# A change to a kernel

A Trainium2 kernel in raw Bass. Each change is traced through the code before it is run; then its result is given, and at the end why.

## The inputs

From the reference program:

~~~python
kernel_name = 'mk_adaln_ffn_d4_seqx_r8_621cd3'
~~~

The reference program's inputs, by name, type and shape:

~~~text
x: float32 [4, 256, 256]
fside_BxSxS_0: float32 [4, 256, 256]
cond_512: float32 [4, 64]
L0_cond_w: float32 [256]
L0_cond_u: float32 [256]
L0_ffn_gate_weight: float32 [128, 256]
L0_ffn_gate_up_proj: float32 [48, 192, 256]
L0_ffn_down_proj: float32 [48, 256, 96]
L0_ffn_old_to_new: int32 [128]
L1_cond_w: float32 [256]
L1_cond_u: float32 [256]
L1_ffn_router_w: float32 [8, 256]
L1_ffn_wg: float32 [8, 256, 176]
L1_ffn_wu: float32 [8, 256, 176]
L1_ffn_wd: float32 [8, 176, 256]
L1_ffn_sg: float32 [256, 352]
L1_ffn_su: float32 [256, 352]
L1_ffn_sd: float32 [352, 256]
L2_cond_w: float32 [256]
L2_cond_u: float32 [256]
L2_ffn_gate_w: float32 [14, 256]
L2_ffn_cls_w: float32 [14, 256]
L2_ffn_extra_scale: float32 [14]
L2_ffn_extra_bias: float32 [14]
L2_ffn_wg: float32 [14, 176, 256]
L2_ffn_wu: float32 [14, 176, 256]
L2_ffn_wd: float32 [14, 256, 176]
L2_ffn_sg: float32 [352, 256]
L2_ffn_su: float32 [352, 256]
L2_ffn_sd: float32 [256, 352]
L3_cond_w: float32 [256]
L3_cond_u: float32 [256]
L3_ffn_gate_weight: float32 [16, 256]
L3_ffn_fc_up_blocks_scale: float32 [16, 16, 128]
L3_ffn_fc_up_global_scale: float32 [1]
L3_ffn_fc_down_blocks_scale: float32 [16, 8, 256]
L3_ffn_fc_down_global_scale: float32 [1]
L3_ffn_fc_up_qweights: int32 [16, 256, 128]
L3_ffn_fc_down_qweights: int32 [16, 128, 256]
~~~

## The kernel

This version passes the check below. Parts that the changes do not touch are left out, as marked.

~~~python
from contextlib import ExitStack
import concourse.bass as bass
from concourse import mybir
P = 128
NB, NT, C = 4, 256, 256
TOK = NB * NT
KT = C // P
HALF = TOK // 2
TT = TOK // P
TH = TT // 2
NL = 4
TD = 64
UNITS = KT * NB
E0, KEPT, CAP, I0 = 128, 48, 96, 96
E1, I1, SH1 = 8, 176, 352
E2, I2, SH2 = 14, 176, 352
E3, I3, GROUP = 16, 128, 16
EPS = 1e-20
CH0 = KEPT * I0 // P
CH = [CH0, -(-(E1 * I1 + SH1) // P), (E2 * I2 + SH2) // P]
EG, AG, BG = 4, 32, 3
assert EG * AG == P and AG * BG == CAP and EG * I0 == BG * P
NGR = KEPT // EG
NCH = NGR * BG
NV = 5
# ... lines 26 to 32 stand in the diff
UPC = 2 * KT * P
DN0 = UPC + P
WC = DN0 + C
GW = [E0, E1, 2 * E2, E3]
G0 = [sum(GW[:l]) for l in range(NL)]
# ... lines 38 to 53 stand in the diff
U16 = mybir.dt.uint16
ALU = mybir.AluOpType
ACT = mybir.ActivationFunctionType
AX = mybir.AxisListType.X
def wait(eng, sem, value):
# ... lines 59 to 66 stand in the diff
        def sb(name, shape, dt=F32):
            return ctx.enter_context(nc.sbuf_tensor(name, shape, dt))
        def sem(name):
# ... lines 70 to 76 stand in the diff
        fwd = sb("fwd", [P, 2, 2, NT])
        bwd = sb("bwd", [P, 2, 2, NT])
        dif = sb("dif", [P, 2, 2, NT])
# ... lines 80 to 86 left out
        oscale = sb("oscale", [P, NL * UNITS])
# ... lines 88 to 90 left out
        iota_s = sb("iota_s", [P, E0])
        iota16 = sb("iota16", [P, P], BF16)
        tri16 = sb("tri16", [P, P], BF16)
        ones16 = sb("ones16", [P, P], BF16)
# ... lines 95 to 101 stand in the diff
        rcs = sb("rcs", [P, 2, E2])
        gsc = sb("gsc", [P, 2])
        ident_s = sb("ident_s", [P, P])
# ... lines 105 to 154 left out
        raw_s = sb("raw_s", [P, 2, 2 * C])
        w3o = sb("w3o", [P, 2, 2 * C])
# ... lines 157 to 175 stand in the diff
        hT_s = sb("hT_s", [P, 2, 2, P])
        sel2 = sb("sel2", [P, TT * E3], BF16)
        gk = sb("gk", [P, 2, TT])
        slot = sb("slot", [P, 2 * TT])
        bf = sb("bf", [P, 2 * TT])
        row16 = sb("row16", [P, 2 * TT], BF16)
# ... lines 182 to 196 stand in the diff
        u_ps = ctx.enter_context(nc.psum_tensor("u_ps", [P, HALF], F32))
        r_ps = ctx.enter_context(nc.psum_tensor("r_ps", [P, 512], F32))
# ... lines 199 to 204 left out
        x_ready, sig_ready, c_ready = sem("x_ready"), sem("sig_ready"), sem("c_ready")
        logits_ready, lgt, rexp, chosen2, pos2_done = (sem("logits_ready"), sem("lgt"), sem("rexp"),
                                                       sem("chosen2"), sem("pos2_done"))
# ... lines 208 to 214 stand in the diff
        xs_in = [sem(f"xs_in{i}") for i in range(XB)]
        w_in = [sem(f"w_in{i}") for i in range(WB)]
        y_out = [sem(f"y_out{i}") for i in range(OB)]
        xs_turned, xs_ready, bu_done, ba_ready, bh_ready, bd_done, o_ready = (
            sem("xs_turned"), sem("xs_ready"), sem("bu_done"), sem("ba_ready"), sem("bh_ready"),
            sem("bd_done"), sem("o_ready"))
# ... lines 221 to 257 left out
        def unit(tensor, q):
            return tensor[:, bass.ds(q, 1), :].rearrange("p a n -> p (a n)")
# ... lines 260 to 262 left out
        def _(sp):
# ... lines 264 to 286 left out
            sp.dma_start(x[:, :, :], xT.rearrange("k p n -> p k n")).then_inc(in_x, 16)
            sp.dma_start(gws[:, :, :], gwT).then_inc(in_gw, 16)
            load_group(0)
            load_group(1)
            for hf in range(2):
                sp.wait_ge(ctok_ready, 2 * hf + 2)
                sp.dma_start(ctab.rearrange("(i p) c -> p i c", p=P)[:, of_half(hf), :], ctok[:, of_half(hf), :]
                             ).then_inc(ctab_in, 16)
            def row0(layer):
                return sum(CH[:layer]) * P
            flat = wglu.rearrange("c p n -> (c p) n")
            def chunk_cols(layer, first, n):
                pieces = []
                while n:
# ... lines 301 to 303 left out
                    first, n = first + m, n - m
                return pieces
            def up_of(c, o, m):
                return wglu[c, :, 0:UPC].rearrange("p (q n) -> p q n", n=P)[:, :, o:o + m]
            def load_shared(layer):
                first = NE[layer] * I1
                wait(sp, shd_done, NSH * (layer - 1))
                at = 0
                for c, o, m in chunk_cols(layer, first, SH1):
                    sp.dma_start(wsu[:, :, at:at + m], up_of(c, o, m)).then_inc(wsh_in, 16)
                    at += m
# ... lines 315 to 347 stand in the diff
                sp.dma_start(raw_q[:, s, :], wq[e]).then_inc(q_in[s], 16)
                for k in range(KT + 1):
                    src = s_up[e, k * NG:(k + 1) * NG, :] if k < KT else s_down[e]
                    cols = slice(k * P, (k + 1) * P) if k < KT else slice(C, 2 * C)
                    n = src.shape[1]
                    sp.dma_start(raw_s[:, s, cols], src.unsqueeze(1).to_broadcast([NG, GROUP, n])
                                 ).then_inc(q_in[s], 16)
            def store_w3(e):
                sp.wait_ge(w3o_ready, e + 1)
                sp.dma_start(w3[e], w3o[:, e % 2, :]).then_inc(w3_in[e % 2], 16)
            for g in range(2, NGR):
# ... lines 359 to 365 stand in the diff
                for hf in range(2):
                    sp.wait_ge(ctok_ready, 4 * layer + 2 * hf + 2)
                    sp.dma_start(ctab.rearrange("(i p) c -> p i c", p=P)[:, of_half(hf), :],
                                 ctok2[:, of_half(hf), :]).then_inc(ctab_in, 16)
                if layer == 1:
# ... lines 371 to 388 stand in the diff
                    sp.dma_start(ysb[:, of_half(hf), :],
                                 ybuf[0:2 * TOK, :].rearrange("(i p j) c -> p i (j c)", p=P, j=2)[:, of_half(hf), :]
# ... lines 391 to 399 stand in the diff
            sp.wait_ge(out_done, 16 * len(BLOCKS))
        @block.tensor
        def _(pe):
            def logits(layer, hf):
                pe.wait_ge(c_ready, 4 * layer + 2 * hf + 2)
# ... lines 405 to 425 left out
            def wkv_sums(o):
                q, buf = UNIT0[o], o % 2
                bank = y_ps[:, buf, 1, :]
                num, den = bank[:, 0:NT], bank[:, NT:2 * NT]
                def add(dst, diagonal, src, start, stop):
                    return pe.matmul(dst, diagonal[:, :], src, start=start, stop=stop, skip_group_check=True)
# ... lines 432 to 438 stand in the diff
                add(bank, ident_s, fwd[:, buf, :, :].rearrange("p f n -> p (f n)"), False, False)
                add(bank, ident_s, bwd[:, buf, :, :].rearrange("p f n -> p (f n)"), False, True
                    ).then_inc(num_ready, 1)
            def logits0(hf):
                pe.wait_ge(c_ready, 2 * hf + 2)
                pe.wait_ge(gwp_ready, 1)
                for i in range(TT)[of_half(hf)]:
                    o = i % TH * KEPT
                    for kt in range(KT):
                        mm = pe.matmul(y_ps[:, 0, hf, o:o + KEPT], cnd[:, kt, i * P:(i + 1) * P],
                                       gwp[:, kt, :], start=kt == 0, stop=kt == KT - 1,
                                       skip_group_check=True)
                mm.then_inc(logits0_done, 1)
            def turn_c(layer, hf):
                wait(pe, ctok_ready, 4 * layer + 2 * hf)
# ... lines 454 to 468 left out
            def lists(hf):
                pe.wait_ge(AB_ready, hf + 1)
                n = BG * NV * EG
                for i in range(TT)[of_half(hf)]:
                    for g in range(NGR):
                        bank, o = (u_ps, r_ps)[g // (NGR // 2)], g % (NGR // 2) * n
                        mm = pe.matmul(bank[:, o:o + n].rearrange("p (k e) -> p k e", e=EG),
# ... lines 476 to 479 left out
                                       skip_group_check=True)
# ... lines 481 to 489 left out
            def up0(g, pair):
# ... lines 491 to 496 left out
                for e in range(2):
                    ee = 2 * pair + e
                    for q in range(2):
                        for kt in range(KT):
                            mm = pe.matmul(bank[:, e, q, :], wup[:, s, q * KT + kt, ee * I0:(ee + 1) * I0],
                                           xT_g[:, s, kt, ee, :], start=kt == 0, stop=kt == KT - 1,
                                           skip_group_check=True)
                mm.then_inc(u0_done, 1)
            def down0(g):
# ... lines 506 to 508 left out
                for b in range(BG):
                    if b == 0:
                        wait(pe, o_lo_ready, BG * g - 1)
                    if b == 2:
                        wait(pe, o_lo_ready, BG * g)
# ... lines 514 to 518 left out
            def combine(g, b, hf):
# ... lines 520 to 522 left out
                first, last = g == b == 0, g == NGR - 1 and b == BG - 1
# ... lines 524 to 529 left out
            def combined(g, b):
                for hf in range(2):
                    mm = combine(g, b, hf)
# ... lines 533 to 539 stand in the diff
                pe.matmul(r_ps[:, POS:POS + TT * n], tri16[:, :], sel2[:, 0:TT * n],
                          start=True, stop=False, skip_group_check=True)
                for d in range(1, TT + 1):
                    mm = pe.matmul(r_ps[:, POS + d * n:POS + (TT + 1) * n], ones16[:, :],
                                   sel2[:, 0:(TT + 1 - d) * n], start=False, stop=d == TT,
                                   skip_group_check=True)
                mm.then_inc(pos2_done, 1)
            def lists2(layer):
                n = BK[layer]
                pe.wait_ge(AB2_ready, layer)
                for ij in range(2 * TT):
                    mm = pe.matmul(r_ps[:, LIST:LIST + 2 * n].rearrange("p (v k) -> p v k", v=2), A2[:, ij, :],
                                   B2[:, :, ij, 0:n], start=ij == 0, stop=ij == 2 * TT - 1,
                                   skip_group_check=True)
                mm.then_inc(lists2_done, 1)
            def shared_gate(layer, k):
                j, hf = k // 2, k % 2
                gk_, m, tok = NSH * (layer - 1) + k, SHW[k // 2], slice(hf * HALF, (hf + 1) * HALF)
                if k == 0:
                    pe.wait_ge(wsh_in, 16 * SHQ[layer])
                    pe.wait_ge(ctok_ready, 4 * layer + 4)
                if k == SHEAD:
                    pe.wait_ge(bh_ready, B0[layer] + BK[layer])
                wait(pe, sha_ready, gk_)
# ... lines 564 to 567 left out
            def shared_up(layer, k):
                j, hf = k // 2, k % 2
                gk_, m, tok = NSH * (layer - 1) + k, SHW[k // 2], slice(hf * HALF, (hf + 1) * HALF)
                wait(pe, shh_ready, gk_)
# ... lines 572 to 583 left out
            def bank2(n):
                return u_ps if n % 2 == 0 else g_ps[:, 0, :]
            def block_turn(layer, b):
                n = B0[layer] + b
                pe.wait_ge(xs_in[n % XB], 16 * (n // XB + 1))
                wait(pe, xs_ready, n)
                wait(pe, bht_ready, min(n - 2, B0[layer] + BK[layer]) if b >= 2 else B0[layer])
                for kt in range(KT):
                    mm = pe.transpose(r_ps[:, kt * P:(kt + 1) * P], xs[:, n % XB, kt * P:(kt + 1) * P],
                                      ident_s[:, :])
# ... lines 594 to 618 stand in the diff
                pe.wait_ge(bh_ready, n + 1)
                pe.wait_ge(xs_ready, min(n + 3, B0[layer] + BK[layer]))
                wait(pe, bht_ready, n)
# ... lines 622 to 625 left out
                else:
                    mm = pe.transpose(r_ps[:, KT * P:(KT + 1) * P], h_s[:, n % 2, 0:P], ident_s[:, :])
# ... lines 628 to 649 stand in the diff
                return pe.value_load(be[0:1, b:b + 1], min_val=0, max_val=NE[layer] - 1)
# ... lines 651 to 696 left out
            for layer in range(1, NL):
                shared = layer < 3
                for hf in range(2):
# ... lines 700 to 715 stand in the diff
                    shared_down(layer, 2)
# ... lines 717 to 740 left out
        def _(act):
# ... lines 742 to 758 left out
            def store_c(layer, hf):
                for n in range(TH // 2):
                    act.wait_ge(ctok_turned, 4 * layer + 2 * hf + n + 1)
                    i = hf * TH + 2 * n
                    dst = (ctok2 if layer else ctok)[:, i:i + 2, :]
# ... lines 764 to 780 left out
            def bank2(n):
                return u_ps if n % 2 == 0 else g_ps[:, 0, :]
# ... lines 783 to 788 left out
            def block_act(layer, b):
# ... lines 790 to 793 left out
                act.activation(a_s[:, n % 2, 0:m], bank2(n)[:, 0:m], f).then_inc(ba_ready, 1)
            def move_h(layer, b):
                n = B0[layer] + b
                act.wait_ge(bt_done, n + 1)
                wait(act, bd_done, n - 1)
# ... lines 799 to 801 left out
            def block_out(layer, b):
                n = B0[layer] + b
                act.wait_ge(bd_done, n + 1)
                wait(act, y_out[n % OB], 16 * (n // OB))
# ... lines 806 to 814 left out
            def scale_w3(e):
                act.wait_ge(deq_ready, e + 1)
                wait(act, w3_in[e % 2], 16 * (e // 2))
                for k in range(2):
                    cols = slice(k * C, (k + 1) * C)
                    ins = act.activation(w3o[:, e % 2, cols], raw_s[:, e % 2, cols], ACT.Copy,
                                         scale=gsc[:, k:k + 1])
# ... lines 822 to 828 stand in the diff
                act.wait_ge(xg_turned, j + 1)
                if b == 0:
                    wait(act, u0_done, 2 * (g - 1))
# ... lines 832 to 834 left out
            def silu0(g, pair):
                act.wait_ge(u0_done, 2 * g + pair + 1)
                wait(act, hT_ready, 2 * g + pair - 1)
                bank = u_ps[0:I0, 0:4 * CAP].rearrange("p (e q n) -> p e q n", e=2, q=2)
                act.activation(a0[:, pair, :, :], bank[:, :, 0, :], ACT.Silu).then_inc(a0_ready, 1)
            def out_hi(g, b):
                j = g * BG + b
                act.wait_ge(d0_done, j + 2 if b == 0 else j + 1)
                wait(act, comb_done, j - BG + 1)
# ... lines 844 to 851 left out
            for hf in range(2):
                act.wait_ge(kmin_ready, hf + 1)
                act.activation(batches(ek, hf), batches(ek, hf), ACT.Exp).then_inc(ek_ready, 1)
# ... lines 855 to 880 left out
            for layer in range(1, NL):
                shared = layer < 3
# ... lines 883 to 900 left out
                for b in range(BK[layer]):
# ... lines 902 to 906 left out
                    if b:
# ... lines 908 to 914 stand in the diff
                if shared:
                    for k in range(SHEAD, NSH):
                        shared_silu(layer, k)
        @block.vector
        def _(dve):
            count = [0]
            def link(ins):
                count[0] += 1
                ins.then_inc(dve_done, 1)
                dve.wait_ge(dve_done, count[0])
# ... lines 925 to 931 left out
            def invert(o, buf, sums=None):
                dve.wait_ge(num_ready, o + 1)
                den = fwd[:, buf, 1, :]
                dve.tensor_scalar(den, den if sums is None else sums[:, NT:2 * NT], 1e-8, None, ALU.max
                                  ).then_inc(R_ready, 1)
                dve.wait_ge(R_ready, o * 3 + 1)
# ... lines 938 to 944 stand in the diff
            dve.wait_ge(in_te, 16)
            dve.tensor_reduce(tfs[:, :], te[:, :, :], AX, ALU.add).then_inc(tf_ready, 1)
            dve.wait_ge(in_fs[0], 16)
            dve.tensor_scalar(batches(ek, 0), batches(fs, 0), 30.0, None, ALU.min).then_inc(kmin_ready, 1)
# ... lines 949 to 975 left out
            def finish0(o):
                sums = y_ps[:, o % 2, 1, :]
                invert(o, o % 2, sums)
                ratio(o, UNIT0[o], o % 2, sums)
            def router0_tables():
                dve.wait_ge(in_rc, 6 * 16)
                dve.tensor_scalar(minus_s[:, :], ident_s[:, :], -1.0, None, ALU.mult).then_inc(minus_ready, 1)
# ... lines 983 to 989 left out
                dve.tensor_reduce(row1[:, :], row[:, :], AX, ALU.add)
# ... lines 991 to 997 stand in the diff
                                      ALU.mult, ALU.add)
                    ins = dve.tensor_scalar(code[:, 1, cols], iota_s[:, 0:TT], float(2 * P), None, ALU.mult)
# ... lines 1000 to 1017 left out
            def cond(layer, hf):
                for m in range(KT):
# ... lines 1020 to 1026 stand in the diff
            def add_y(layer, hf):
                if layer == 0:
# ... lines 1029 to 1042 left out
            def choose(src, n):
                order = iota_s[:, 0:n].unsqueeze(1).to_broadcast([P, TT, n])
                for j in range(2):
                    first = pick[:, j, :, 0:n]
# ... lines 1047 to 1076 left out
            def whole(dst, src, scale, shift):
                link(dve.tensor_scalar(src[1], src[0], scale, shift, ALU.mult, ALU.add))
                link(dve.tensor_scalar(src[1], src[1], MAGIC, None, ALU.add))
                return dve.tensor_scalar(dst, src[1], -MAGIC, None, ALU.add)
            def slots(layer):
                n, k = NE[layer], BK[layer]
# ... lines 1083 to 1093 stand in the diff
                link(ins)
                link(dve.tensor_reduce(slot[:, :], part[:, :, :, 0:n].rearrange("p j i e -> p (j i) e"), AX, ALU.add))
# ... lines 1096 to 1099 left out
            def slot_tables(layer):
                k = BK[layer]
                dve.tensor_tensor(A2[:, :, :], iota16[:, :].unsqueeze(1).to_broadcast([P, 2 * TT, P]),
                                  row16[:, :].unsqueeze(2).to_broadcast([P, 2 * TT, P]), ALU.is_equal)
                link(dve.tensor_tensor(O2[:, :, 0:k], iota16[:, 0:k].unsqueeze(1).to_broadcast([P, 2 * TT, k]),
                                       blk2[:, :].unsqueeze(2).to_broadcast([P, 2 * TT, k]), ALU.is_equal))
                for v in range(2):
                    ins = dve.tensor_tensor(B2[:, v, :, 0:k], O2[:, :, 0:k],
# ... lines 1108 to 1114 stand in the diff
                dve.tensor_scalar(be[:, 0:k], bef[:, 0:k], float(n - 1), None, ALU.min).then_inc(be_ready, 1)
            def read_lists2(layer):
# ... lines 1117 to 1122 left out
                dve.tensor_scalar(idx_g[:, 0:k], half_t[:, 0:k], -MAGIC, 0.0, ALU.add, ALU.max).then_inc(idxg_ready, 1)
# ... lines 1124 to 1126 left out
                dve.tensor_scalar(idx_s[:, 0:k], took[:, 0:k], -1.0, None, ALU.add).then_inc(idx2_ready, 1)
            def shared_product(layer, k):
                n, m = NSH * (layer - 1) + k, SHW[k // 2]
                dve.wait_ge(sha_ready, n + 1)
                dve.wait_ge(shu_done, n + 1)
                wait(dve, shd_done, n - 1)
                dve.tensor_tensor(h_sh[0:m, k % 2, :], act_sh[0:m, k % 2, :], g_ps[0:m, 0, :], ALU.mult
                                  ).then_inc(shh_ready, 1)
            def block_hidden(layer, b):
                n = B0[layer] + b
                wait(dve, bt_done, n - 1)
# ... lines 1138 to 1145 left out
            def unpack(e):
                s = e % 2
                dve.wait_ge(q_in[s], 16 * (2 + KT) * (e // 2 + 1))
                dve.scalar_tensor_tensor(out=raw_s[:, s, :], in0=raw_q[:, s, :], scalar=-8.0, in1=raw_s[:, s, :],
                                         op0=ALU.add, op1=ALU.mult).then_inc(deq_ready, 1)
            def wkv_part(q, ph):
                buf, dec = q % 2, decay[:, q:q + 1].to_broadcast([P, NT])
                num, den = fwd[:, buf, 0, :], fwd[:, buf, 1, :]
                both = fwd[:, buf, :, :].rearrange("p f n -> p (f n)")
# ... lines 1155 to 1161 stand in the diff
                    dve.tensor_tensor_scan(fwd[:, buf, ph, :], dec, unit(src, q % UNITS), 0.0, ALU.mult, ALU.add)
                    link(dve.tensor_tensor_scan(bwd[:, buf, ph, ::-1], dec, unit_back(src, q % UNITS), 0.0,
                                                ALU.mult, ALU.add))
                elif ph == 2:
                    link(dve.tensor_tensor(both, both, bwd[:, buf, :, :].rearrange("p f n -> p (f n)"), ALU.add))
                    link(dve.tensor_tensor(both, both, dif[:, buf, :, :].rearrange("p f n -> p (f n)"), ALU.add))
# ... lines 1168 to 1174 stand in the diff
                return dve.scalar_tensor_tensor(out=dst, in0=src, scalar=-1.0, in1=src, op0=ALU.mult,
                                                op1=ALU.max)
            def route_choose(hf):
# ... lines 1178 to 1188 left out
                dve.tensor_tensor(lg0[:, half, :], lg0[:, half, :],
                                  v8[:, half, 0:1].to_broadcast([P, TH, KEPT]), ALU.subtract).then_inc(shifted, 1)
# ... lines 1191 to 1335 left out
            for layer in range(1, NL):
# ... lines 1337 to 1363 stand in the diff
                        cond(layer + 1, hf)
# ... lines 1365 to 1371 stand in the diff
            def wkv_sum(o, buf):
                pool.wait_ge(scan_ready, o + 1)
                pool.wait_ge(dif_ready, (o - UNITS) * 2 + 2)
# ... lines 1375 to 1377 left out
                pool.wait_ge(sum_ready, o - UNITS + 1)
                pool.tensor_tensor(s, s, dif[:, buf, :, :].rearrange("p f n -> p (f n)"), ALU.add
                                   ).then_inc(num_ready, 1)
            def euk_v(o):
                if o == UNITS // 2:
                    pool.wait_ge(euk_ready, 2)
                wait(pool, num_ready, o - 1)
                pool.tensor_tensor(dif[:, o % 2, 0, :], unit(R, UNIT0[o]), unit(fs, UNIT0[o]), ALU.mult
                                   ).then_inc(eukv_ready, 1)
            def tables():
                pool.wait_ge(in_rc, 6 * 16)
                for i in range(TT):
                    ins = pool.tensor_scalar(iota_tok[:, i * P:(i + 1) * P], iota_s[:, :], float(i * P), None, ALU.add)
# ... lines 1391 to 1397 stand in the diff
            def gather(g, b):
                j = g * BG + b
                wait(pool, xg_turned, j - XG + 1)
# ... lines 1401 to 1417 left out
            for g in range(NGR):
                q = UNITS + g
                if q % UNITS == 0:
                    pool.wait_ge(euk_ready, 2 + q // UNITS)
# ... lines 1422 to 1452 left out
def constants():
    import numpy as np
    sels = []
    for n_exp, inter, shared, chunks in ((KEPT, I0, 0, CH[0]), (E1, I1, SH1, CH[1]), (E2, I2, SH2, CH[2])):
        rows = n_exp + (shared > 0)
        s = np.zeros((P, chunks * P), np.float32)
        for e in range(n_exp + (shared > 0)):
            cols = slice(e * inter, (e + 1) * inter) if e < n_exp else slice(e * inter, e * inter + shared)
# ... lines 1461 to 1468 left out
    return sels, sel3, np.eye(P, dtype=np.float32), tri, iota
# ... lines 1470 to 1489 left out
    flat = {n: a["L1_ffn_" + n].transpose(1, 0, 2).reshape(C, -1) for n in ("wg", "wu")}
# ... lines 1491 to 1525 left out
~~~

## The check

Each version is built for the chip and then run in the instruction-level simulator with its race detector on. The run must end, and the outputs must be finite and agree with the reference within bounds. A version can fail by a data race, a semaphore race, a deadlock, NaN or inf, wrong values, a read of memory that it has not written, or a refusal by the build. The simulator fills memory that was never written with NaN and refuses most reads of bytes that still belong to an earlier tile. The race detector takes semaphore waits and drains, with what follows from them, as order. Queue order serves between TensorE's matmuls and transposes, except in the row-tile case below; on another engine it does not order a compute instruction's write after an earlier compute instruction's read, whatever the distance. It also counts as data races, when nothing orders them, two engines on one PSUM bank and 32-partition quadrant, reads included; two matmuls from different row tiles of one tiling mode into one bank and quadrant; and two Pool instructions in which different Q7 cores both read or both write the same 16 partitions, the cores being counted from each operand's start partition. A wait on an engine's compute instruction covers its earlier compute instructions. Most reads of SBUF or PSUM bytes last written under another tensor's name are refused, padding included.

## Change 1, to the kernel above

~~~diff
--- before.py
+++ after.py
@@ -26,7 +26,9 @@
 MARK = -3e38
 XG = 6
 NE = [0, E1, E2, E3]
-BK = [0] + [2 * TT + n - 1 for n in NE[1:]]
+NP = [0, 1, 1, 2]
+GS = [0] + [P // k for k in NP[1:]]
+BK = [0] + [-(-(2 * TOK // GS[l] + NE[l] - 1) // NP[l]) for l in range(1, NL)]
 B0 = [sum(BK[:l]) for l in range(NL)]
 IH = I1 // 2
 KG = [0, 2 * (E1 + 1), 2 * (E2 + 1), 2 * E3]
@@ -38,16 +40,22 @@
 NG = P // GROUP
 SHW = [P, P, SH1 - 2 * P]
 NSH, SHEAD = 6, 3
-XB, OB, WB = 6, 3, 4
-RC = E2 * I2
-RBASE = [0, RC - E1 * I1, 0]
-EARLY = RBASE[1] // P
-Q0 = [0, UNITS + NGR, UNITS + NGR + 5]
-QN = [0, 5, 7]
+XB, OB, WB = 6, 3, 16
+RW = 2 * KT * E2 * I2
+UP1 = RW - 2 * KT * E1 * I1
+assert E1 * 2 * C <= UP1 and WB * 2 * C <= RW
+BM, GM = max(BK), max(k * n for k, n in zip(NP, BK))
+RL = [0, UNITS, 2 * UNITS, E2 * 2]
+assert RL[3] >= 3 * UNITS
+Q0 = [0, UNITS + NGR, UNITS + NGR + 6]
+QN = [0, 6, 6]
+DQ = [0, 10, 6]
+assert Q0[2] + QN[2] == NL * UNITS and 4 * (QN[1] - 1) <= BK[1] and 4 * (QN[2] - 1) <= BK[2]
+assert sum(DQ) == E3 and 2 * DQ[1] <= BK[1] and 2 * DQ[2] <= BK[2]
 SHQ = [0]
+NDE = UNITS
 for _l, _n in ((1, E1 * I1), (2, E2 * I2)):
     SHQ.append(SHQ[-1] + (_n + SH1 - 1) // P - _n // P + 1 + len(SHW))
-assert Q0[2] + QN[2] == NL * UNITS and 4 * QN[1] <= BK[1] and 4 * QN[2] <= BK[2]
 MAGIC = 12582912.0
 assert I1 == I2 and SH1 == SH2 and TT * max(GW[1:]) <= 224
 F32, F32R, BF16, I32 = mybir.dt.float32, mybir.dt.float32r, mybir.dt.bfloat16, mybir.dt.int32
@@ -59,8 +67,9 @@
     if not isinstance(value, int) or value > 0:
         eng.wait_ge(sem, value)
 def unpacked(layer, b):
-    e = 2 * (b // 4) + b % 4 + 2 * QN[1] * (layer - 1)
-    return e if layer < 3 and b % 4 < 2 and b < 4 * QN[layer] and e < E3 else None
+    return DQ[layer - 1] + b // 2 if layer < 3 and b % 2 == 0 and 0 <= b < 2 * DQ[layer] else None
+def at_R(q):
+    return RL[q // UNITS] + q % UNITS
 def build(nc, xT, fT, cond, wu, o2n_row, o2n_col, gwT, rconst, gscale, wglu, wq, s_up, s_down, sel3,
           ident, tri, iota, out):
     with ExitStack() as ctx:
@@ -70,7 +79,7 @@
             return ctx.enter_context(nc.semaphore(name))
         x = sb("x", [P, KT, TOK])
         cnd = sb("cnd", [P, KT, TOK])
-        R = sb("R", [P, NL * UNITS, NT])
+        R = sb("R", [P, RL[3] + UNITS, NT])
         fs = sb("fs", [P, UNITS, NT])
         ek = sb("ek", [P, UNITS, NT])
         ekv = sb("ekv", [P, UNITS, NT])
@@ -95,7 +104,7 @@
         ones_f = sb("ones_f", [P, E3])
         row1 = sb("row1", [P, 1])
         scrap = sb("scrap", [P, 1])
-        spare = sb("spare", [P, BK[3]])
+        spare = sb("spare", [P, BM])
         code = sb("code", [P, 2, 2 * TT], BF16)
         wsu = sb("wsu", [P, 2 * KT, SH1])
         wsd = sb("wsd", [P, len(SHW), C])
@@ -157,19 +166,16 @@
         with ExitStack() as tables:
             def sbt(name, shape, dt=F32):
                 return tables.enter_context(nc.sbuf_tensor(name, shape, dt))
-            less = sbt("less", [P, BK[3], E3])
+            less = sbt("less", [P, GM, E3])
             A2 = sbt("A2", [P, 2 * TT, P], BF16)
-            O2 = sbt("O2", [P, 2 * TT, BK[3]], BF16)
-            B2 = sbt("B2", [P, 2, 2 * TT, BK[3]], BF16)
+            O2 = sbt("O2", [P, 2 * TT, BM], BF16)
+            B2 = sbt("B2", [P, 2, 2 * TT, BM], BF16)
             lg = sbt("lg", [P, TT, 3 * E3])
             ex = sbt("ex", [P, TT, 2 * E3])
             pick = sbt("pick", [P, 2, TT, E3])
             part = sbt("part", [P, 2, TT, E3])
-        wr = sb("wr", [P, WB, 2 * C])
+        o_s = sb("o_s", [P, OB, C])
         xs = sb("xs", [P, XB, C])
-        o_s = sb("o_s", [P, OB, C])
-        wR = sb("wR", [P, 2 * KT, RC])
-        w3r = wR[:, :, :].rearrange("p q n -> p (q n)")[:, 0:E3 * 2 * C].rearrange("p (e n) -> p e n", e=E3)
         xT_s = sb("xT_s", [P, 2, KT, P])
         a_s = sb("a_s", [P, 2, I1])
         h_s = sb("h_s", [P, 2, I1])
@@ -182,15 +188,21 @@
         blk2 = sb("blk2", [P, 2 * TT], BF16)
         nb = sb("nb", [P, 2, E3])
         incl = sb("incl", [P, E3])
-        bef = sb("bef", [P, BK[3]])
-        be = sb("be", [P, BK[3]], I32)
-        took = sb("took", [P, BK[3]])
-        empty = sb("empty", [P, BK[3]])
-        half_t = sb("half_t", [P, BK[3]])
-        idx_g = sb("idx_g", [P, BK[3]], I32)
-        idx_s = sb("idx_s", [P, BK[3]], I32)
+        bef = sb("bef", [P, GM])
+        be = sb("be", [P, GM], I32)
+        took = sb("took", [P, BM])
+        empty = sb("empty", [P, BM])
+        half_t = sb("half_t", [P, BM])
+        idx_g = sb("idx_g", [P, BM], I32)
+        idx_s = sb("idx_s", [P, BM], I32)
+        wR = sb("wR", [P, RW])
+        wU = [None, wR[:, UP1:RW].rearrange("p (q n) -> p q n", q=2 * KT),
+              wR[:, :].rearrange("p (q n) -> p q n", q=2 * KT)]
+        wD = [None, wR[0:IH, 0:E1 * 2 * C],
+              R[0:IH, 0:E2 * 2, :].rearrange("p a n -> p (a n)")]
+        w3r = wR[:, 0:WB * 2 * C].rearrange("p (w n) -> p w n", w=WB)
         w3 = nc.dram_tensor("w3", (E3, P, 2 * C), F32, kind="Internal").ap()
-        ybuf = nc.dram_tensor("ybuf", (2 * TOK + BK[3] * P, C), F32, kind="Internal").ap()
+        ybuf = nc.dram_tensor("ybuf", (2 * TOK + BM * P, C), F32, kind="Internal").ap()
         ctab = nc.dram_tensor("ctab", (TOK, C), F32, kind="Internal").ap()
         y_ps = ctx.enter_context(nc.psum_tensor("y_ps", [P, KT, 2, HALF], F32))
         g_ps = ctx.enter_context(nc.psum_tensor("g_ps", [P, 2, HALF], F32))
@@ -208,7 +220,7 @@
         AB2_ready, lists2_done, idx2_ready, be_ready, gk_ready, diag_ready = (
             sem("AB2_ready"), sem("lists2_done"), sem("idx2_ready"), sem("be_ready"), sem("gk_ready"),
             sem("diag_ready"))
-        up_in, wsh_in, q_in = sem("up_in"), sem("wsh_in"), [sem("q_in0"), sem("q_in1")]
+        up_in, down_in, wsh_in, q_in = sem("up_in"), [None, sem("down_in1"), sem("down_in2")], sem("wsh_in"), [sem("q_in0"), sem("q_in1")]
         deq_ready, w3o_ready, w3_in = sem("deq_ready"), sem("w3o_ready"), [sem("w3_in0"), sem("w3_in1")]
         shg_done, shu_done, sha_ready, shh_ready, shd_done = (
             sem("shg_done"), sem("shu_done"), sem("sha_ready"), sem("shh_ready"), sem("shd_done"))
@@ -315,33 +327,34 @@
                 for j, n in enumerate(SHW):
                     r = row0(layer) + first + j * P
                     sp.dma_start(wsd[0:n, j, :], flat[r:r + n, DN0:DN0 + C]).then_inc(wsh_in, 16)
-            def load_up(layer, q, c0, c1):
-                cols = slice(RBASE[layer] + c0 * P, RBASE[layer] + c1 * P)
-                first = sum(CH[:layer])
-                sp.dma_start(wR[:, q, cols].rearrange("p (c n) -> p c n", n=P),
-                             wglu[first + c0:first + c1, :, q * P:(q + 1) * P].rearrange("c p n -> p c n")
+            def load_up(layer, q):
+                n, first = NE[layer] * I1 // P, sum(CH[:layer])
+                sp.dma_start(wU[layer][:, q, 0:n * P].rearrange("p (c n) -> p c n", n=P),
+                             wglu[first:first + n, :, q * P:(q + 1) * P].rearrange("c p n -> p c n")
                              ).then_inc(up_in, 16)
-            def load_late_up():
-                sp.wait_ge(bu_done, B0[1] + BK[1])
+            def load_down(layer, e0, e1):
+                r = row0(layer)
+                sp.dma_start(wD[layer][:, e0 * 2 * C:e1 * 2 * C].rearrange("p (a n) -> p a n", n=C),
+                             flat[r + e0 * I1:r + e1 * I1, DN0:DN0 + C].rearrange("(a i) n -> i a n", i=IH)
+                             ).then_inc(down_in[layer], 16)
+            def load_up2():
+                sp.wait_ge(bd_done, B0[2])
                 for q in range(2 * KT):
-                    load_up(2, q, EARLY, RC // P)
-                sp.dma_start(wR[:, :, RC // P * P:RC], up_of(CH[0] + CH[1] + RC // P, 0, RC % P)
+                    load_up(2, q)
+                n = E2 * I2 // P
+                sp.dma_start(wU[2][:, :, n * P:E2 * I2], up_of(sum(CH[:2]) + n, 0, E2 * I2 % P)
                              ).then_inc(up_in, 16)
-            def load_block(layer, b):
-                n = B0[layer] + b
-                w = n % WB
-                wait(sp, bd_done, n - WB + 1)
-                e = sp.value_load(be[0:1, b:b + 1], min_val=0, max_val=NE[layer] - 1)
-                sp.dma_start(wr[0:IH, w, :].rearrange("p (h n) -> p h n", h=2),
-                             flat[bass.ds(e * I1 + row0(layer), I1), DN0:DN0 + C]
-                             .rearrange("(h i) n -> i h n", h=2)).then_inc(w_in[w], 16)
-            def load_w3():
-                sp.wait_ge(bu_done, B0[3])
+            def load_parts():
+                sp.wait_ge(be_ready, 3)
                 for s in range(2):
                     sp.wait_ge(w3_in[s], 16 * E3 // 2)
-                for e in range(0, E3, 4):
-                    sp.dma_start(w3r[:, e:e + 4, :], w3[e:e + 4, :, :].rearrange("e p n -> p e n")
-                                 ).then_inc(up_in, 16)
+                for t in range(NP[3] * BK[3]):
+                    w = t % WB
+                    if t >= WB:
+                        sp.wait_ge(bd_done, B0[3] + (t - WB) // NP[3] + 1)
+                    e = sp.value_load(be[0:1, t:t + 1], min_val=0, max_val=E3 - 1)
+                    sp.dma_start(w3r[:, w, :], w3[bass.ds(e, 1), :, :].rearrange("a p n -> p (a n)")
+                                 ).then_inc(w_in[w], 16)
             def load_q(e):
                 s = e % 2
                 wait(sp, w3o_ready, e - 1)
@@ -359,7 +372,8 @@
                 load_group(g)
                 if g - 2 < 2 * KT:
                     sp.wait_ge(idx_ready, 1)
-                    load_up(1, g - 2, 0, E1 * I1 // P)
+                    load_up(1, g - 2)
+                    load_down(1, 2 * g - 4, 2 * g - 2)
                 if g == NGR // 2:
                     load_shared(1)
             for layer in range(1, NL):
@@ -371,18 +385,14 @@
                     load_q(0)
                     load_q(1)
                 if layer < 3:
-                    sp.wait_ge(be_ready, layer)
-                    for b in range(WB):
-                        load_block(layer, b)
-                for b in range(WB, BK[layer] if layer < 3 else 0):
-                    e = unpacked(layer, b - WB)
-                    if e is not None:
+                    sp.wait_ge(c_ready, 4 * layer + 4)
+                    load_down(2, *((0, NDE), (NDE, E2))[layer - 1])
+                    for e in range(DQ[layer - 1], DQ[layer - 1] + DQ[layer]):
                         store_w3(e)
                         if e + 2 < E3:
                             load_q(e + 2)
-                    load_block(layer, b)
-                    if layer == 1 and b - WB in (2, 6, 10, 14):
-                        load_up(2, (b - WB) // 4, 0, EARLY)
+                else:
+                    load_parts()
                 for w in range(OB):
                     sp.wait_ge(y_out[w], 16 * len(range(w, B0[layer] + BK[layer], OB)))
                 for hf in range(2):
@@ -391,9 +401,7 @@
                                  ).then_inc(y_in[hf], 16)
                 if layer == 1:
                     load_shared(2)
-                    load_late_up()
-                if layer == 2:
-                    load_w3()
+                    load_up2()
             for n, (hf, m) in enumerate(BLOCKS):
                 sp.wait_ge(x_ready, (NL - 1) * len(BLOCKS) + n + 1)
                 sp.dma_start(out[m, :, hf * HALF:(hf + 1) * HALF], blk(x, hf, m)).then_inc(out_done, 16)
@@ -432,7 +440,7 @@
                 wait(pe, R_ready, 3 * (o - 1))
                 pe.wait_ge(eukv_ready, o + 1)
                 add(num, ident_s, dif[:, buf, 0, :], True, False)
-                add(den, ident_s, unit(R, q), False, False)
+                add(den, ident_s, unit(R, at_R(q)), False, False)
                 pe.wait_ge(scan_ready, o + 1)
                 add(num, minus_s, unit(ekv, q), False, False)
                 add(den, minus_s, unit(ek, q), False, False)
@@ -533,7 +541,7 @@
                 mm.then_inc(comb_done, 1)
             POS = 224
             LIST = POS + (TT + 1) * E3
-            assert LIST + 2 * BK[3] <= 512
+            assert LIST + 2 * BM <= 512
             def positions2(layer):
                 n = NE[layer]
                 pe.wait_ge(chosen2, layer)
@@ -594,25 +602,29 @@
                 mm.then_inc(xs_turned, 1)
             def block_up(layer, b, e):
                 n = B0[layer] + b
-                w, s = n % WB, n % 2
+                s = n % 2
                 pe.wait_ge(xs_ready, n + 1)
                 wait(pe, bh_ready, n - 1)
                 if layer < 3:
                     if b == 0:
-                        pe.wait_ge(up_in, 16 * (2 * KT if layer == 1 else 6 * KT + 1))
+                        pe.wait_ge(up_in, 16 * (2 * KT if layer == 1 else 4 * KT + 1))
+                        pe.wait_ge(down_in[layer], 16 * (2 * KT if layer == 1 else 2))
                     if b < 2:
                         pe.wait_ge(shh_ready, NSH * (layer - 1) + SHEAD)
-                    cols = wR[:, :, bass.ds(e * I1 + RBASE[layer], I1)].rearrange("p (q k) n -> p k q n", k=KT)
+                    cols = wU[layer][:, :, bass.ds(e * I1, I1)].rearrange("p (q k) n -> p k q n", k=KT)
                     for kt in range(KT):
                         mm = pe.matmul(bank2(n)[:, 0:2 * I1].rearrange("p (q n) -> p q n", q=2), xT_s[:, s, kt, :],
                                        cols[:, kt, :, :], start=kt == 0, stop=kt == KT - 1, skip_group_check=True)
                 else:
-                    if b == 0:
-                        pe.wait_ge(up_in, 16 * (6 * KT + 1 + E3 // 4))
-                    own = w3r[:, bass.ds(e, 1), :].rearrange("p a n -> p (a n)")
+                    t = NP[3] * b
+                    for g in range(NP[3]):
+                        pe.wait_ge(w_in[(t + g) % WB], 16 * ((t + g) // WB + 1))
                     for kt in range(KT):
-                        mm = pe.matmul(bank2(n)[:, 0:P], xT_s[:, s, kt, :], own[:, kt * P:(kt + 1) * P],
-                                       start=kt == 0, stop=kt == KT - 1, skip_group_check=True)
+                        for g in range(NP[3]):
+                            part = slice(g * GS[3], (g + 1) * GS[3])
+                            mm = pe.matmul(bank2(n)[part, 0:P], xT_s[:, s, kt, part],
+                                           w3r[:, (t + g) % WB, kt * P:(kt + 1) * P],
+                                           start=kt == 0, stop=kt == KT - 1, skip_group_check=True)
                 mm.then_inc(bu_done, 1)
             def turn_h(layer, b):
                 n = B0[layer] + b
@@ -628,22 +640,23 @@
                 mm.then_inc(bt_done, 1)
             def block_down(layer, b, e):
                 n = B0[layer] + b
-                w, s = n % WB, n % 2
+                s = n % 2
                 pe.wait_ge(bht_ready, n + 1)
                 wait(pe, o_ready, n)
                 dst = g_ps[:, 1, s * C:(s + 1) * C]
                 if layer < 3:
-                    pe.wait_ge(w_in[w], 16 * (n // WB + 1))
+                    own = wD[layer][:, bass.ds(e * 2 * C, 2 * C)]
                     for h in range(2):
-                        mm = pe.matmul(dst, hT_s[0:IH, s, h, :], wr[0:IH, w, h * C:(h + 1) * C], start=h == 0,
-                                       stop=h == 1, skip_group_check=True)
+                        mm = pe.matmul(dst, hT_s[0:IH, s, h, :], own[:, h * C:(h + 1) * C], start=h == 0, stop=h == 1,
+                                       skip_group_check=True)
                 else:
-                    own = w3r[:, bass.ds(e, 1), :].rearrange("p a n -> p (a n)")
-                    mm = pe.matmul(dst, hT_s[:, s, 0, :], own[:, C:2 * C], start=True, stop=True,
-                                   skip_group_check=True)
+                    for g in range(NP[3]):
+                        part = slice(g * GS[3], (g + 1) * GS[3])
+                        mm = pe.matmul(dst[part, :], hT_s[:, s, 0, part], w3r[:, (NP[3] * b + g) % WB, C:2 * C],
+                                       start=True, stop=True, skip_group_check=True)
                 mm.then_inc(bd_done, 1)
             def expert(layer, b):
-                if b >= BK[layer]:
+                if layer == 3 or b >= BK[layer]:
                     return None
                 if b == 0:
                     pe.wait_ge(be_ready, layer)
@@ -700,16 +713,15 @@
                     logits(layer, hf)
                 for hf in range(2):
                     turn_c(layer, hf)
+                positions2(layer)
                 if shared:
                     shared_gate(layer, 0)
-                positions2(layer)
-                if shared:
                     shared_up(layer, 0)
                     shared_gate(layer, 1)
+                lists2(layer)
+                if shared:
                     shared_up(layer, 1)
                     shared_down(layer, 0)
-                lists2(layer)
-                if shared:
                     shared_down(layer, 1)
                     shared_gate(layer, 2)
                     shared_up(layer, 2)
@@ -822,7 +834,7 @@
                 ins.then_inc(w3o_ready, 1)
             def exp_uk(layer):
                 act.wait_ge(uk_more, layer)
-                e = R[:, layer * UNITS:(layer + 1) * UNITS, :]
+                e = R[:, RL[layer]:RL[layer] + UNITS, :]
                 act.activation(e, e, ACT.Exp).then_inc(euk_ready, 1)
             def move_x(g, b):
                 j = g * BG + b
@@ -908,7 +920,7 @@
                         block_out(layer, b - 1)
                     if b < TT:
                         gate_diagonals(layer, b)
-                    e = unpacked(layer, b)
+                    e = unpacked(layer, b - 1)
                     if e is not None:
                         scale_w3(e)
                 block_out(layer, BK[layer] - 1)
@@ -938,7 +950,7 @@
                 dve.reciprocal(den, den).then_inc(R_ready, 1)
             def ratio(o, q, buf, sums=None):
                 dve.wait_ge(R_ready, o * 3 + 2)
-                dve.scalar_tensor_tensor(out=unit(R, q), in0=fwd[:, buf, 0, :] if sums is None else sums[:, 0:NT],
+                dve.scalar_tensor_tensor(out=unit(R, at_R(q)), in0=fwd[:, buf, 0, :] if sums is None else sums[:, 0:NT],
                                          scalar=oscale[:, bass.ds(q, 1)], in1=fwd[:, buf, 1, :],
                                          op0=ALU.mult, op1=ALU.mult).then_inc(R_ready, 1)
                 dve.wait_ge(R_ready, o * 3 + 3)
@@ -991,7 +1003,7 @@
                 link(dve.tensor_scalar(remap[:, :], iota_s[:, 0:KEPT], o2n_c[:, 0:1], None, ALU.is_equal))
                 dve.tensor_copy(remap16[:, :], remap[:, :]).then_inc(tables_ready, 1)
                 link(dve.tensor_scalar(row1[:, :], row1[:, :], 1.0, None, ALU.add))
-                dve.tensor_scalar(spare[:, :], iota_s[:, 0:BK[3]], float(P), float(2 * TOK), ALU.mult, ALU.add)
+                dve.tensor_scalar(spare[:, :], iota_s[:, 0:BM], float(P), float(2 * TOK), ALU.mult, ALU.add)
                 for j in range(2):
                     cols = slice(j * TT, (j + 1) * TT)
                     dve.tensor_scalar(code[:, 0, cols], row1[:, 0:1].to_broadcast([P, TT]), 2.0, j - 1.0,
@@ -1020,7 +1032,7 @@
                     dve.wait_ge(sig_ready, 4 * layer + 2 * hf + m + 1)
                     q = layer * UNITS + m * NB + hf * NB // 2
                     dve.tensor_tensor(blk(cnd, hf, m), blk(cnd, hf, m),
-                                      R[:, q:q + NB // 2, :].rearrange("p a n -> p (a n)"), ALU.mult
+                                      R[:, at_R(q):at_R(q) + NB // 2, :].rearrange("p a n -> p (a n)"), ALU.mult
                                       ).then_inc(c_ready, 1)
             def spread(v, n):
                 return v.unsqueeze(2).to_broadcast([P, TT, n])
@@ -1083,11 +1095,11 @@
                 dve.wait_ge(pos2_done, layer)
                 pos = r_ps[:, 224:224 + TT * n].rearrange("p (i e) -> p i e", e=n)
                 count = r_ps[:, 224 + TT * n:224 + (TT + 1) * n]
-                link(whole(nb[:, 0, 0:n], (count, nb[:, 1, 0:n]), 1.0 / P, 0.5 - 0.5 / P))
+                link(whole(nb[:, 0, 0:n], (count, nb[:, 1, 0:n]), 1.0 / GS[layer], 0.5 - 0.5 / GS[layer]))
                 link(dve.tensor_tensor_scan(incl[:, 0:n], ones_f[:, 0:n], nb[:, 0, 0:n], 0.0, ALU.mult, ALU.add))
                 link(dve.tensor_tensor(nb[:, 1, 0:n], incl[:, 0:n], nb[:, 0, 0:n], ALU.subtract))
                 at = lg[:, :, 0:n]
-                link(dve.scalar_tensor_tensor(out=at, in0=nb[:, 1:2, 0:n].to_broadcast([P, TT, n]), scalar=float(P),
+                link(dve.scalar_tensor_tensor(out=at, in0=nb[:, 1:2, 0:n].to_broadcast([P, TT, n]), scalar=float(GS[layer]),
                                               in1=pos, op0=ALU.mult, op1=ALU.add))
                 for j in range(2):
                     ins = dve.tensor_tensor(part[:, j, :, 0:n], pick[:, j, :, 0:n], at, ALU.mult)
@@ -1108,7 +1120,7 @@
                                             code[:, v, :].unsqueeze(2).to_broadcast([P, 2 * TT, k]), ALU.mult)
                 ins.then_inc(AB2_ready, 1)
             def block_experts(layer):
-                n, k = NE[layer], BK[layer]
+                n, k = NE[layer], NP[layer] * BK[layer]
                 link(dve.tensor_tensor(less[:, 0:k, 0:n], incl[:, 0:n].unsqueeze(1).to_broadcast([P, k, n]),
                                        iota_s[:, 0:k].unsqueeze(2).to_broadcast([P, k, n]), ALU.is_le))
                 link(dve.tensor_reduce(bef[:, 0:k], less[:, 0:k, 0:n], AX, ALU.add))
@@ -1155,7 +1167,7 @@
                 if ph < 2:
                     dv, d = dif[:, buf, 0, :], dif[:, buf, 1, :]
                     if ph == 0:
-                        link(dve.tensor_tensor(d, unit(R, q), unit(ek, q % UNITS), ALU.subtract))
+                        link(dve.tensor_tensor(d, unit(R, at_R(q)), unit(ek, q % UNITS), ALU.subtract))
                     else:
                         dve.tensor_tensor(dv, d, unit(fs, q % UNITS), ALU.mult)
                     src = (ekv, ek)[ph]
@@ -1168,7 +1180,7 @@
                     link(dve.tensor_scalar(den, den, 1e-8, None, ALU.max))
                 else:
                     link(dve.reciprocal(den, den))
-                    dve.scalar_tensor_tensor(out=unit(R, q), in0=num, scalar=oscale[:, q:q + 1], in1=den,
+                    dve.scalar_tensor_tensor(out=unit(R, at_R(q)), in0=num, scalar=oscale[:, q:q + 1], in1=den,
                                              op0=ALU.mult, op1=ALU.mult).then_inc(wkv_done, 1)
                     dve.wait_ge(wkv_done, q - Q0[1] + 1)
             def magnitude(dst, src):
@@ -1337,27 +1349,29 @@
                 shared = layer < 3
                 router(layer)
                 slots(layer)
+                slot_tables(layer)
                 if shared:
                     shared_product(layer, 0)
-                slot_tables(layer)
-                if shared:
-                    shared_product(layer, 1)
                 read_lists2(layer)
                 block_experts(layer)
                 if shared:
+                    shared_product(layer, 1)
                     shared_product(layer, 2)
                 if layer == 1:
                     dve.wait_ge(euk_ready, 1 + NL)
                 for b in range(BK[layer]):
                     block_hidden(layer, b)
-                    if layer < 3 and b < 4 * QN[layer]:
+                    if layer < 3 and b < 4 * (QN[layer] - 1):
                         wkv_part(Q0[layer] + b // 4, b % 4)
                     e = unpacked(layer, b)
                     if e is not None:
                         unpack(e)
                 if shared:
+                    q = Q0[layer] + QN[layer] - 1
                     for k in range(SHEAD, NSH):
                         shared_product(layer, k)
+                        for ph in range(2 * (k - SHEAD), min(2 * (k - SHEAD) + 2, 4)):
+                            wkv_part(q, ph)
                 for hf in range(2):
                     add_y(layer, hf)
                     if layer < NL - 1:
@@ -1365,7 +1379,7 @@
         @block.gpsimd
         def _(pool):
             def wkv_dif(o, q, src_q, buf):
-                e, dv, d = unit(R, q), dif[:, buf, 0, :], dif[:, buf, 1, :]
+                e, dv, d = unit(R, at_R(q)), dif[:, buf, 0, :], dif[:, buf, 1, :]
                 pool.tensor_tensor(d, e, unit(ek, src_q), ALU.subtract).then_inc(dif_ready, 1)
                 pool.wait_ge(dif_ready, (o - UNITS) * 2 + 1)
                 pool.tensor_tensor(dv, d, unit(fs, src_q), ALU.mult).then_inc(dif_ready, 1)
@@ -1391,7 +1405,7 @@
                 ins.then_inc(iota_ready, 1)
             def add_u(layer):
                 for kt in range(KT):
-                    q = layer * UNITS + kt * NB
+                    q = RL[layer] + kt * NB
                     ins = pool.tensor_scalar(R[:, q:q + NB, :], fs[:, kt * NB:(kt + 1) * NB, :],
                                              wus[:, layer, 1, kt:kt + 1], 30.0, ALU.add, ALU.min)
                 ins.then_inc(uk_more, 1)
~~~

### Trace

1. Hunks in order.
- Constants: NP, GS, BK change. WB becomes 16; RW, UP1, BM, GM, RL, Q0, QN, DQ, NDE are new or altered.
- `unpacked` takes one expert per even block, and `at_R` is new.
- R grows to 36 units; `spare`, `less`, O2, B2 are resized.
- `wr` is gone, `o_s` now precedes `xs`, and wR moves behind the index tensors with views wU, wD, w3r. Down weights of layer 2 live in R.
- `down_in` semaphores are added. SP gets `load_up`, `load_down`, `load_up2`, `load_parts`.
- PE: `at_R`, layer 3 blocks as two 64-row halves, a new order of positions2, lists2 and shared work.
- ACT: `exp_uk` indexing, and `scale_w3` one block later.
- DVE: `at_R`, GS in slots, a new order, the last wkv unit among the shared products.
- Pool: `at_R`, `add_u` by RL.

2. Constants by hand. BK[1] = 16+7 = 23, BK[2] = 16+13 = 29, BK[3] = ceil((32+15)/2) = 24. B0 = 0, 0, 23, 52. BM = 29, GM = 48. RL = 0, 8, 16, 28. Q0[1] = 8+12 = 20, Q0[2] = 26, and 26+6 = 32 = NL*UNITS. 4*5 = 20 fits 23 and 29; DQ sums to 16; 20 ≤ 23 and 12 ≤ 29. RW = 9856, UP1 = 4224, E1*2*C = 4096, WB*2*C = 8192. LIST = 224+144 = 368, and 368+58 = 426 ≤ 512. Every assert holds.

3. Do the tables alias live tensors in the new layout? The bytes per partition after the tables scope opens are: less 0–3072, A2 –7168, O2 –8096, B2 –9952, lg –11488, ex –12512, pick –13536, part –14560. Over them come o_s 0–3072, xs –9216, xT_s –11264, a_s –12672, h_s –14080, hT_s –16128. sel2 and later lie beyond the tables.
The critical one is `less`, written by block_experts after `idxg_ready`, when gathers into xs may already run. It covers 48*16*4 = 3072 bytes, exactly o_s. o_s is written only in block_out after `act.wait_ge(bd_done, n + 1)`. In layers 1 and 2 the PE reaches bd_done through `pe.wait_ge(be_ready, layer)`; in layer 3 through w_in, whose loads follow `sp.wait_ge(be_ready, 3)`. xs covers A2, O2 and part of B2, which are finished with when lists2_done has been taken. The gather's own wait is left out.
Next layer's lg, ex, pick and part follow add_y, hence y_in, y_out, o_ready and bd_done, so PE and ACT are finished with xT_s through hT_s. Closed, given the waits in the left-out lines.

4. Space. wr gives back 8192 bytes, R takes 4096, the index tensors a little. At this depth the total falls; the peak of other scopes cannot be formed.

5. Are R's units overwritten while needed? wD[2] is units 0..27 on partitions 0..87. In layer 1, `load_down(2, 0, 8)` writes units 0..15 after `sp.wait_ge(c_ready, 4 * layer + 4)` = 8, when cond(0) and cond(1) have read them. The wkv parts of layer 1 handle q = 20..25, so units 20..23 and 28, 29: disjoint. In layer 2, experts 8..13 go to units 16..27 after c_ready 12, past cond(2). The wkv parts then write units 30..35. Pool and PE reads of early units feed DVE through dif_ready and num_ready, so c_ready covers them. Closed.

6. Down weight layout. Source `"(a i) n -> i a n"`, i = 88, gives a = 2e+h. The read `own[:, h*C:(h+1)*C]` from column e*512 agrees. Layer 1 issues for g = 2..5: experts 0-2, 2-4, 4-6, 6-8, so 64 on down_in[1], which is 16*2*KT. Layer 2 issues two, 32. Only the full totals are waited on.

7. wR reuse. load_up2 waits `bd_done >= 23`, behind every layer 1 block matmul. It makes 4 loads of 19*128 = 2432 columns plus one of 32: 2464 = E2*I2. up_in reaches 64+80 = 144 = 16*9. Layer 3 slots are filled after be_ready 3, behind all of layer 2 through y_in. Closed.

8. Part ring. t = 0..15 load freely. t = 16 waits bd_done 53, block 0 done, which used slots 0 and 1; t = 47 waits 52+15+1 = 68, block 15, which used slot 15. PE waits `w_in[(t+g)%WB]` at 16, 32, 48. Loads of one slot never overlap, since bd_done implies the earlier w_in wait. `be` has 48 entries, all written by block_experts with k = 48.

9. Half-block matmuls. Output partitions 0..63 and 64..127, K = 128 in both: different column tiles, one row tile. Do the interleaved start flags clear each other? The order is g0 start, g1 start, g0 add, g1 add. The Trainium skill's PSUM page has first_mm clear only the bank's written quadrants, here 0-1 and 2-3, so each sum survives. In block_down each half is a single matmul with start and stop; clearing bits leaves the other half-bank's data alone.

10. Slot arithmetic. ceil(count/64) as round(c/64 + 0.5 - 1/128): c = 64 gives 1.492, so 1; c = 65 gives 1.508, so 2. At most 47 parts, under 48. A slot still splits into 128-row blocks, 24 of them; the line for that is left out and unchanged.

11. Does the new order deadlock? PE: positions2, gate0, up0, gate1, lists2, up1, down0, down1, gate2, up2. DVE: slots, slot_tables, product0, read_lists2, block_experts, product1, product2. lists2 needs AB2_ready, before product0. up1 needs shh_ready 1, given by product0, which needs up0. product1 needs shu_done 2, and up1 follows lists2. down1 needs product1; product2 needs shd_done 1 (down0) and up2, which needs product1. No cycle. positions2 now precedes gate0, so ACT must produce rexp before its first shared_silu; those ACT lines are left out.

12. Dequantisation. Layer 1: b = 0, 2, ..., 18 give e = 0..9; layer 2: b = 0..10 give 10..15. ACT scales at b+1 ≤ 19. load_q(e+2) follows w3o_ready e+1, so raw_q and raw_s are free. w3_in reaches 128 on both, as load_parts waits. Closed.

13. Last wkv unit: k = 3 runs phases 0, 1; k = 4 runs 2, 3; k = 5 none. wkv_done waits run 1..12 in q order. The dependent steps are linked or waited on. cond(layer+1) comes later. Closed.

14. Operands: `w3[bass.ds(e, 1), :, :].rearrange("a p n -> p (a n)")` merges a size-1 dim whose stride is not n's length; one index makes it harmless in meaning. at_R needs a plain integer; the printed callers give one.

15. Forecast: no fault found. The riskiest access is layer 2 down weights loaded over R, closed by `sp.wait_ge(c_ready, 4 * layer + 4)`. Remaining risk lies in ACT's unseen order and in the builder's view of the size-1 merge.

Verdict before the run: it passes the check (chance of passing: 75 in 100).

### Result

The version passed the check. It also gave the right result on a Trainium2 chip.

## Why change 1 passed

A near version failed with a semaphore race:

~~~text
SemaphoreRace: PE (I-2321) waits for semaphore $127 down_in >= 64, which can be met by SP (I-84) (incremented it to 16), SP (I-93) (incremented it to 32), SP (I-102) (incremented it to 48), SP (I-111) (incremented it to 64) and also by SP (I-93) (incremented it to 32), SP (I-102) (incremented it to 48), SP (I-111) (incremented it to 64), SP (I-167) (incremented it to 80): on hardware the wait may pass after either.
~~~

From that version to this one:

~~~diff
--- before.py
+++ after.py
@@ -221,5 +221,5 @@
             sem("AB2_ready"), sem("lists2_done"), sem("idx2_ready"), sem("be_ready"), sem("gk_ready"),
             sem("diag_ready"))
-        up_in, down_in, wsh_in, q_in = sem("up_in"), sem("down_in"), sem("wsh_in"), [sem("q_in0"), sem("q_in1")]
+        up_in, down_in, wsh_in, q_in = sem("up_in"), [None, sem("down_in1"), sem("down_in2")], sem("wsh_in"), [sem("q_in0"), sem("q_in1")]
         deq_ready, w3o_ready, w3_in = sem("deq_ready"), sem("w3o_ready"), [sem("w3_in0"), sem("w3_in1")]
         shg_done, shu_done, sha_ready, shh_ready, shd_done = (
@@ -337,5 +337,5 @@
                 sp.dma_start(wD[layer][:, e0 * 2 * C:e1 * 2 * C].rearrange("p (a n) -> p a n", n=C),
                              flat[r + e0 * I1:r + e1 * I1, DN0:DN0 + C].rearrange("(a i) n -> i a n", i=IH)
-                             ).then_inc(down_in, 16)
+                             ).then_inc(down_in[layer], 16)
             def load_up2():
                 sp.wait_ge(bd_done, B0[2])
@@ -609,5 +609,5 @@
                     if b == 0:
                         pe.wait_ge(up_in, 16 * (2 * KT if layer == 1 else 4 * KT + 1))
-                        pe.wait_ge(down_in, 16 * (2 * KT if layer == 1 else 2 * KT + 2))
+                        pe.wait_ge(down_in[layer], 16 * (2 * KT if layer == 1 else 2))
                     if b < 2:
                         pe.wait_ge(shh_ready, NSH * (layer - 1) + SHEAD)
~~~

It passes because each layer's down weights count on their own semaphore. Four layer 1 loads bring `down_in[1]` to 64, and two layer 2 loads bring `down_in[2]` to 32. PE waits for these full totals.

The order would break easily because `load_down(2, 0, 8)` is issued during layer 1. The last wait before it is `sp.wait_ge(c_ready, 4 * layer + 4)`, and that follows neither PE's first layer 1 block, where the `down_in` wait stands, nor any other wait for the layer 1 loads' `down_in` count. In the near version all loads used one `down_in`. PE I-2321 waited for 64, which I-84, I-93, I-102 and I-111 meet, but so do I-93, I-102, I-111 and I-167. I-167 is likely that early layer 2 load; the message does not name its code line. By the message, the wait could then be met without I-84's increment.

The rule comes from the message, and the Trainium skill's DMA page agrees: transfers in flight that share a semaphore can fill each other's count. The three differing places, the declaration, `.then_inc(down_in[layer], 16)` and the wait, remove the ambiguity.

`up_in` still serves both layers safely, because `load_up2` first takes `sp.wait_ge(bd_done, B0[2])`, which follows PE's layer 1 wait. Before the change, the down weights of layers 1 and 2 used one `w_in` per slot. The passing version ran correctly on a chip; the near version has no chip run shown.

The trace in hindsight. The forecast was right. Step 6 decided the point in question: 64 on `down_in[1]`, 32 on `down_in[2]`, full totals only. It did not say that the first layer 2 load is ordered neither after PE's layer 1 wait nor after any other wait for the layer 1 loads' `down_in` count, which is why the split is needed; step 15 put the risk in the overwrite of R instead. Steps 3, 10 and 11 leaned on left-out lines: the gather's wait, the split of slots into blocks, and ACT's order. The pass settles these for the run made, along with step 14's doubt about the size-1 merge.

To carry over. When a prefetch for a later layer is moved ahead of an earlier layer's consumer wait, check that its DMA increments cannot count toward that wait: give it its own semaphore, or issue it after something that follows the wait or the increments that the wait counts.
